# A change to a kernel

A Trainium2 kernel in raw Bass. Each change is traced through the code before it is run; then its result is given, and at the end why.

## The inputs

From the reference program:

~~~python
kernel_name = 'mk_flamingo_gated_d1_seqx_r4_97c036'
~~~

The reference program's inputs, by name, type and shape:

~~~text
x: float32 [2, 1024, 256]
ctx_1024: float32 [2, 77, 256]
mask_BxS2_bk0: bool [2, 77]
g_xattn: float32 [1]
g_ffn: float32 [1]
L0_xattn_Wq: float32 [256, 256]
L0_xattn_bq: float32 [256]
L0_xattn_Wk: float32 [512, 256]
L0_xattn_bk: float32 [512]
L0_xattn_Wfc: float32 [256, 256]
L0_xattn_bfc: float32 [256]
L0_ffn_k0: bool [512, 1024]
L0_ffn_k1: bool [1024, 1024]
L0_ffn_k2: bool [1024, 256]
L0_ffn_s0: float32 []
L0_ffn_s1: float32 []
L0_ffn_s2: float32 []
~~~

## The kernel

This version passes the check below. Parts that the changes do not touch are left out, as marked.

~~~python
from contextlib import ExitStack
import numpy as np
import concourse.bass as bass
from concourse import mybir
P = 128
B, S, D, L, H = 2, 1024, 256, 77, 1024
CHUNK = 512
NC = B * S // CHUNK
CB = S // CHUNK
T = CHUNK // P
KD = D // P
KH = H // P
BL = B * L
HB = 2 * KH
TB = 512 // D
HALVES = T // TB
HALF = CHUNK // HALVES
W1_BY_ACT = 3
WARM_UP = 9
NF = 4
N_SCALE = 2.0 ** 10
W0_SCALE = 2.0 ** -4
W1_SCALE = 2.0 ** -10
OUT_SCALE = 4.0 / (N_SCALE * W0_SCALE * W1_SCALE)
MASKED = -1e30
EPS = 1e-5
STAT_STEPS = 2
RSTD_STEPS = 5
QUERY_STEPS = STAT_STEPS + RSTD_STEPS
NORM_STEPS = 4 + STAT_STEPS + RSTD_STEPS
X1_STEP = 4
def flamingo_kernel(nc, x, xT, ctxT, wkT, wvT, wq, wfcT, bias_cols, bfc, mask, scalars, k0, k1, k2, out):
    f32, f16, u8, i32 = mybir.dt.float32, mybir.dt.float16, mybir.dt.uint8, mybir.dt.int32
    ALU, ACT, AX = mybir.AluOpType, mybir.ActivationFunctionType, mybir.AxisListType
    x_rows = x.rearrange("(c p t) d -> p c t d", c=NC, p=P)
    out_rows = out.rearrange("(c p t) d -> p c t d", c=NC, p=P)
    ctx = ExitStack()
    with ctx:
        def sb(name, shape, dt=f32):
            return ctx.enter_context(nc.sbuf_tensor(name, shape, dt))
        def sem(name):
            return ctx.enter_context(nc.semaphore(name))
        x_sb = sb("x_sb", [P, NC, T, D])
# ... lines 44 to 47 left out
        wq_sb = sb("wq_sb", [P, KD, D])
        wfcT_sb = sb("wfcT_sb", [P, KD, D])
        cols = sb("cols", [P, 6])
        bfc_sb = sb("bfc_sb", [L, D])
        mask_sb = sb("mask_sb", [P, BL], u8)
        scal = sb("scal", [P, 5])
        k0_sb = sb("k0_sb", [P, 2 * KD, H], u8)
        k1_sb = sb("k1_sb", [P, KH, H], u8)
# ... lines 56 to 62 left out
        ones = sb("ones", [P, P])
        wq_mean = sb("wq_mean", [P, 2, KD])
        wqc = sb("wqc", [P, KD, D])
        bq_wide = sb("bq_wide", [P, KD, P])
        KT = sb("KT", [P, B, KD, L])
        VT = sb("VT", [P, B, KD, L])
        warm_up = sb("warm_up", [P, 512], f16)
        G = sb("G", [P, KD, NC, L])
        key_bias = sb("key_bias", [P, NC, L])
# ... lines 72 to 87 left out
                self.wait_bearer = sb(f"{name}_wait_bearer", [P, 2])
                self.step = sem(f"{name}_step")
                self.std_done = sem(f"{name}_std_done")
        queries = Rows("queries", T)
        norms = [Rows(f"norms{h}", TB) for h in range(HALVES)]
        scores = sb("scores", [P, T, L])
        neg_max = sb("neg_max", [P, T])
        probs = sb("probs", [P, T, L])
        prob_sum = sb("prob_sum", [P, T])
        row_scale = sb("row_scale", [P, 2, T])
# ... lines 98 to 101 left out
        h2 = [sb(f"h2_{h}", [P, KH, CHUNK], f16) for h in ("hi", "lo")]
        hid = [ctx.enter_context(nc.psum_tensor(f"hid{i}", [P, 512], f32)) for i in range(NF)]
        aux = [ctx.enter_context(nc.psum_tensor(f"aux{i}", [P, 512], f32)) for i in range(4)]
        ps_K, ps_V, ps_G = (h[:, 0:L * KD].rearrange("p (a b) -> p a b", a=KD) for h in hid[0:3])
        ps_qb, ps_V2 = hid[3][:, 0:L], aux[2][0:L, 0:D]
        ps_scores, ps_probsT, ps_rows, ps_nT = ([aux[i], aux[j]] for i, j in ((0, 3), (1, 3), (2, 3), (0, 1)))
        ps_scores = [s[:, 0:TB * L].rearrange("p (t l) -> p t l", t=TB) for s in ps_scores]
        ps_rows = [s[:, :].rearrange("p (t d) -> p t d", t=TB) for s in ps_rows]
        ps_nT = [s[:, :].rearrange("p (k n) -> p k n", k=KD) for s in ps_nT]
        ctx_in, wk_in, wv_in, wq_in, wfc_in = sem("ctx_in"), sem("wk_in"), sem("wv_in"), sem("wq_in"), sem("wfc_in")
        cols_in, scal_in, mask_in, bfc_in = sem("cols_in"), sem("scal_in"), sem("mask_in"), sem("bfc_in")
        x_in = [sem(f"x_in{c}") for c in range(NC)]
        x_in_second = sem("x_in_second")
        xT_in = [sem(f"xT_in{h}") for h in range(HALVES)]
        k0_in, k1_in, k2_in = sem("k0_in"), [sem(f"k1_in{i}") for i in range(2)], sem("k2_in")
        ident_step = sem("ident_step")
        ones_set, warm_up_set = sem("ones_set"), sem("warm_up_set")
        setup_step = sem("setup_step")
        wqc_done, bq_wide_done = sem("wqc_done"), sem("bq_wide_done")
        K_mm, G_mm, qb_mm, V_mm, V2_mm = sem("K_mm"), sem("G_mm"), sem("qb_mm"), sem("V_mm"), sem("V2_mm")
        key_bias_done = sem("key_bias_done")
        KT_done, VT_done, G_done, V2_done = sem("KT_done"), sem("VT_done"), sem("G_done"), sem("V2_done")
        gates_done, weight_scale_done = sem("gates_done"), sem("weight_scale_done")
        W1_by_act_done = sem("W1_by_act_done")
        W0_parts_done, W0_done, W1_done, W2_done = (sem("W0_parts_done"), sem("W0_done"),
                                                     sem("W1_done"), sem("W2_done"))
# ... lines 128 to 136 left out
        both = range(HALVES)
        def tiles_of(h):
            return range(h * TB, (h + 1) * TB)
        def span(h):
            return slice(h * TB, (h + 1) * TB)
        def groups_before(c, part):
            return HB * part if part is not None else HB * c + HB
        def columns(part):
            return slice(0, CHUNK) if part is None else slice(part * HALF, (part + 1) * HALF)
        def at(tensor, c):
            return tensor[:, c] if isinstance(c, int) else tensor[:, bass.ds(c, 1)]
        @block.sync
        def _(sp):
            sp.dma_start(wq_sb[:], wq).then_inc(wq_in, 16)
            sp.dma_start(ctxT_sb[:], ctxT).then_inc(ctx_in, 16)
            sp.dma_start(wkT_sb[:], wkT).then_inc(wk_in, 16)
            sp.dma_start(wvT_sb[:], wvT).then_inc(wv_in, 16)
            sp.dma_start(x_sb[:, 0, span(0)], x_rows[:, 0, span(0)]).then_inc(x_in[0], 16)
            sp.dma_start(x_sb[:, 0, span(1)], x_rows[:, 0, span(1)]).then_inc(x_in_second, 16)
            sp.dma_start(xT_sb[:, 0], xT[:, 0, 0]).then_inc(xT_in[0], 16)
            sp.dma_start(wfcT_sb[:], wfcT).then_inc(wfc_in, 16)
            sp.dma_start(k0_sb[:], k0).then_inc(k0_in, 16)
            for i in range(2):
                part = slice(i * KH // 2, (i + 1) * KH // 2)
                sp.dma_start(k1_sb[:, part], k1[:, part]).then_inc(k1_in[i], 16)
            sp.dma_start(xT_sb[:, 1], xT[:, 0, 1]).then_inc(xT_in[1], 16)
            sp.dma_start(k2_sb[:], k2).then_inc(k2_in, 16)
            for c in range(1, NC):
                sp.dma_start(x_sb[:, c], x_rows[:, c]).then_inc(x_in[c], 16)
            def load_xT(c):
                for h in both:
                    sp.wait_ge(scores_mm[h], c)
                    sp.dma_start(xT_sb[:, h], xT[:, c, h] if isinstance(c, int) else xT[:, bass.ds(c, 1), h])\
                        .then_inc(xT_in[h], 16)
            def store(c):
                sp.wait_ge(rows_done, T * c + T)
                sp.dma_start(at(out_rows, c), at(x_sb, c)).then_inc(stored, 16)
            load_xT(1)
            store(0)
            with sp.Fori(1, NC - 1) as c:
                load_xT(c + 1)
                store(c)
            for t in range(T):
                sp.wait_ge(rows_done, T * (NC - 1) + t + 1)
                sp.dma_start(out_rows[:, NC - 1, t], x_sb[:, NC - 1, t]).then_inc(stored, 16)
            sp.wait_ge(stored, 16 * (NC - 1 + T))
        @block.gpsimd
        def _(pool):
            nc.gpsimd.memset(warm_up[:], 0.0).then_inc(warm_up_set, 1)
            pool.dma_start(cols[:], bias_cols).then_inc(cols_in, 16)
            pool.dma_start(scal[:], scalars.partition_broadcast(P)).then_inc(scal_in, 16)
            pool.dma_start(mask_sb[:], mask.partition_broadcast(P)).then_inc(mask_in, 16)
            pool.dma_start(bfc_sb[:], bfc.partition_broadcast(L)).then_inc(bfc_in, 16)
            nc.gpsimd.memset(ones[:], 1.0).then_inc(ones_set, 1)
            nc.gpsimd.memset(ident[:], 0.0).then_inc(ident_step, 1)
            pool.wait_ge(ident_step, 1)
            nc.gpsimd.affine_select(out=ident[:], in_=ident[:], compare_op=ALU.not_equal, fill=1.0, base=0,
                                    pattern=[[-1, P]], channel_multiplier=1).then_inc(ident_step, 1)
            pool.wait_ge(weight_scale_done, 1)
            pool.wait_ge(k0_in, 16)
            for i, part in enumerate((W0_top, W0_bottom)):
                nc.gpsimd.tensor_scalar(part[:], k0_sb[:, i * KD:(i + 1) * KD], weight_scale[:, i:i + 1], 0.0,
                                        ALU.mult, ALU.add).then_inc(W0_parts_done, 1)
            pool.wait_ge(W0_parts_done, 2)
            nc.gpsimd.tensor_tensor(W0[:], W0_top[:], W0_bottom[:], ALU.add).then_inc(W0_done, 1)
            for k in range(W1_BY_ACT, KH):
                if k in (W1_BY_ACT, KH // 2):
                    pool.wait_ge(k1_in[k // (KH // 2)], 16)
                nc.gpsimd.tensor_scalar(W1[:, k], k1_sb[:, k], weight_scale[:, 2:3], weight_scale[:, 3:4],
                                        ALU.mult, ALU.add).then_inc(W1_done, 1)
            pool.wait_ge(k2_in, 16)
            nc.gpsimd.tensor_scalar(W2[:], k2_sb[:], 2.0, -1.0, ALU.mult, ALU.add).then_inc(W2_done, 1)
        @block.scalar
        def _(act):
            act.preload_act_table(ACT.Sqrt)
            def root_queries(c):
                act.wait_ge(queries.step, QUERY_STEPS * c + STAT_STEPS + 1)
                nc.scalar.activation(queries.std[:], queries.var_eps[:], ACT.Sqrt).then_inc(queries.std_done, 1)
            def root_norms(c, halves):
                for h in halves:
                    act.wait_ge(norms[h].step, NORM_STEPS * (c + 1) - RSTD_STEPS + 1)
                    nc.scalar.activation(norms[h].std[:], norms[h].var_eps[:], ACT.Sqrt).then_inc(norms[h].std_done, 1)
            def exponentials(c, halves):
                for h in halves:
                    act.wait_ge(neg_max_done[h], c + 1)
                    for t in tiles_of(h):
                        nc.scalar.activation(probs[:, t], scores[:, t], ACT.Exp, bias=neg_max[:, t:t + 1], scale=1.0,
                                             accum_out=prob_sum[:, t:t + 1]).then_inc(probs_done[h], 1)
            def copy_probsT(c, halves):
                for h in halves:
                    act.wait_ge(probsT_mm[h], c + 1)
                    nc.scalar.activation(probsT[:, h * HALF:(h + 1) * HALF], ps_probsT[h][0:L, 0:HALF],
                                         ACT.Copy).then_inc(probsT_done[h], 1)
            def split_hi(c, halves):
                for h in halves:
                    act.wait_ge(nT_mm[h], c + 1)
                    nc.scalar.activation(nT[0][:, :, h * HALF:(h + 1) * HALF], ps_nT[h], ACT.Copy,
                                         scale=N_SCALE).then_inc(nT_hi_done[h], 1)
            def mlp(c, part, next_c, halves):
                tokens = columns(part)
                width = tokens.stop - tokens.start
                for n in range(HB):
                    h = (h1, h2)[n // KH][0]
                    act.wait_ge(hidden_mm, groups_before(c, part) + n + 1)
                    nc.scalar.activation(h[:, n % KH, tokens], hid[n % NF][:, 0:width], ACT.Relu).then_inc(hi_done, 1)
                    if halves and n == 7:
                        if part is None:
                            root_queries(next_c)
                        exponentials(next_c, halves)
                    if halves and n == 9:
                        copy_probsT(next_c, halves)
                    if halves and n == 12:
                        root_norms(next_c, halves)
                    if part == 0 and n == 14:
                        root_queries(c + 1)
                if halves:
                    split_hi(next_c, halves)
            def evacuate_K(b):
                act.wait_ge(K_mm, b + 1)
                for m in range(KD):
                    nc.scalar.activation(KT[:, b, m], ps_K[:, m], ACT.Identity,
                                         bias=cols[:, m:m + 1]).then_inc(KT_done, 1)
            def evacuate_G(b):
                act.wait_ge(G_mm, b + 1)
                for c in range(b * CB, (b + 1) * CB):
                    nc.scalar.activation(G[:, :, c], ps_G, ACT.Copy).then_inc(G_done, 1)
            def evacuate_V(b):
                act.wait_ge(V_mm, b + 1)
                for m in range(KD):
                    nc.scalar.activation(VT[:, b, m], ps_V[:, m], ACT.Identity,
                                         bias=cols[:, KD + m:KD + m + 1]).then_inc(VT_done, 1)
            def scale_W1(k):
                nc.scalar.activation(W1[:, k], k1_sb[:, k], ACT.Identity, bias=weight_scale[:, 3:4],
                                     scale=weight_scale[:, 2:3]).then_inc(W1_by_act_done, 1)
            act.wait_ge(cols_in, 16)
            evacuate_K(0)
            evacuate_V(0)
            evacuate_G(0)
            root_queries(0)
            act.preload_act_table(ACT.Exp)
            act.wait_ge(weight_scale_done, 1)
            act.wait_ge(k1_in[0], 16)
            for k in range(W1_BY_ACT - 1):
                scale_W1(k)
            exponentials(0, [0])
            act.wait_ge(scal_in, 16)
            nc.scalar.activation(gates[:], scal[:, 0:2], ACT.Tanh).then_inc(gates_done, 1)
            copy_probsT(0, [0])
            act.preload_act_table(ACT.Sqrt)
            scale_W1(W1_BY_ACT - 1)
            evacuate_K(1)
            evacuate_V(1)
            evacuate_G(1)
            root_norms(0, [0])
            split_hi(0, [0])
            mlp(0, 0, 0, [1])
            mlp(0, 1, 1, both)
            with act.Fori(1, NC - 1) as c:
                mlp(c, None, c + 1, both)
            mlp(NC - 1, None, None, [])
        @block.vector
        def _(dve):
            V = nc.vector
            def tile(c, t):
                return x_sb[:, c, t] if isinstance(c, int) else x_sb[:, bass.ds(c, 1), t]
            def statistics(c, rows):
                for r, base, tiles in rows:
                    for i, t in enumerate(tiles):
                        last = V.bn_stats(r.stats[:, i], tile(c, t))
                    last.then_inc(r.step, 1)
                for r, base, tiles in rows:
                    dve.wait_ge(r.step, base + 1)
                    V.tensor_copy(r.wait_bearer[:, 1:2], scal[:, 0:1])
                    for i, t in enumerate(tiles):
                        last = V.bn_aggr(r.mean_var[:, i], r.stats[:, i])
                    last.then_inc(r.step, 1)
            def row_rstd(c, rows):
                for r, base, _ in rows:
                    dve.wait_ge(r.step, base)
                    V.tensor_scalar(r.var_eps[:], r.mean_var[:, :, 1], EPS, None, ALU.add).then_inc(r.step, 1)
                for r, base, _ in rows:
                    dve.wait_ge(r.std_done, c + 1)
                    V.reciprocal(r.guess[:], r.std[:]).then_inc(r.step, 1)
                for r, base, _ in rows:
                    dve.wait_ge(r.step, base + 2)
                    V.tensor_tensor(r.newton[:, 0], r.guess[:], r.guess[:], ALU.mult).then_inc(r.step, 1)
                for r, base, _ in rows:
                    dve.wait_ge(r.step, base + 3)
                    V.scalar_tensor_tensor(r.newton[:, 1], r.newton[:, 0], -0.5, r.var_eps[:],
                                           ALU.mult, ALU.mult).then_inc(r.step, 1)
                for r, base, _ in rows:
                    dve.wait_ge(r.step, base + 4)
                    V.scalar_tensor_tensor(r.rstd[:], r.newton[:, 1], 1.5, r.guess[:],
                                           ALU.add, ALU.mult).then_inc(r.step, 1)
            def query_rstd(c):
                statistics(c, [(queries, QUERY_STEPS * c, range(T))])
                row_rstd(c, [(queries, QUERY_STEPS * c + STAT_STEPS, range(T))])
            def softmax_max(c, halves):
                dve.wait_ge(queries.step, QUERY_STEPS * (c + 1))
                for h in halves:
                    dve.wait_ge(scores_mm[h], c + 1)
                    for t in tiles_of(h):
                        last = V.scalar_tensor_tensor(scores[:, t], ps_scores[h][:, t - h * TB],
                                                      queries.rstd[:, t:t + 1], at(key_bias, c), ALU.mult, ALU.add)
                    last.then_inc(norms[h].step, 1)
                    dve.wait_ge(norms[h].step, NORM_STEPS * c + 1)
                    V.reduce_max(neg_max[:, span(h)], scores[:, span(h)], AX.X, negate=True).then_inc(neg_max_done[h], 1)
            def residual_and_norm(c, halves):
                base = NORM_STEPS * c
                for h in halves:
                    dve.wait_ge(probs_done[h], TB * c + TB)
                    V.reciprocal(row_scale[:, 0, span(h)], prob_sum[:, span(h)]).then_inc(norms[h].step, 1)
                for h in halves:
                    dve.wait_ge(norms[h].step, base + 2)
                    V.tensor_scalar(row_scale[:, 1, span(h)], row_scale[:, 0, span(h)], gate_x[:, bass.ds(c, 1)],
                                    None, ALU.mult).then_inc(norms[h].step, 1)
                for h in halves:
                    dve.wait_ge(norms[h].step, base + 3)
                    dve.wait_ge(values_mm[h], c + 1)
                    for t in tiles_of(h):
                        last = V.scalar_tensor_tensor(tile(c, t), ps_rows[h][:, t - h * TB], row_scale[:, 1, t:t + 1],
                                                      tile(c, t), ALU.mult, ALU.add)
                    last.then_inc(norms[h].step, 1)
                for h in halves:
                    dve.wait_ge(norms[h].step, base + X1_STEP)
                    V.tensor_copy(norms[h].wait_bearer[:, 0:1], scal[:, 0:1])
                statistics(c, [(norms[h], base + X1_STEP, tiles_of(h)) for h in halves])
                row_rstd(c, [(norms[h], base + X1_STEP + STAT_STEPS, tiles_of(h)) for h in halves])
                for h in halves:
                    dve.wait_ge(norms[h].step, base + NORM_STEPS)
                    for i, t in enumerate(tiles_of(h)):
                        V.tensor_scalar(xn[:, t], tile(c, t), norms[h].mean_var[:, i, 0:1], norms[h].rstd[:, i:i + 1],
                                        ALU.subtract, ALU.mult).then_inc(xn_done[h], 1)
            def split_lo(c, halves):
                for h in halves:
                    tokens = slice(h * HALF, (h + 1) * HALF)
                    dve.wait_ge(nT_hi_done[h], c + 1)
                    V.scalar_tensor_tensor(nT[1][:, :, tokens], ps_nT[h], N_SCALE, nT[0][:, :, tokens],
                                           ALU.mult, ALU.subtract).then_inc(nT_lo_done[h], 1)
            def mlp(c, part, next_c, halves):
                tokens = columns(part)
                width = tokens.stop - tokens.start
                for n in range(HB):
                    hi, lo = (h1, h2)[n // KH]
                    dve.wait_ge(hi_done, groups_before(c, part) + n + 1)
                    V.scalar_tensor_tensor(lo[:, n % KH, tokens], hid[n % NF][:, 0:width], 0.0, hi[:, n % KH, tokens],
                                           ALU.max, ALU.subtract).then_inc(lo_done, 1)
                    if halves and n == 7:
                        if part is None:
                            query_rstd(next_c)
                        softmax_max(next_c, halves)
                    if halves and n == 10:
                        residual_and_norm(next_c, halves)
                    if part == 0 and n == 13:
                        dve.wait_ge(x_in[c + 1], 16)
                        query_rstd(c + 1)
                if halves:
                    split_lo(next_c, halves)
                for h in both if part is None else [part]:
                    for i, t in enumerate(tiles_of(h)):
                        if halves:
                            if i == 0:
                                dve.wait_ge(rows_mm, HALVES * c + h + 1)
                            rows = ps_rows[h][:, i]
                        else:
                            dve.wait_ge(rows_mm, HALVES * c + t + 1)
                            rows = hid[t][:, 0:D]
                        V.scalar_tensor_tensor(tile(c, t), rows, out_gate[:, 2:3], tile(c, t),
                                               ALU.mult, ALU.add).then_inc(rows_done, 1)
            dve.wait_ge(scal_in, 16)
            V.tensor_scalar(signs[:, 0], scal[:, 2:4], 0.0, None, ALU.is_lt).then_inc(setup_step, 1)
            dve.wait_ge(setup_step, 1)
            V.scalar_tensor_tensor(signs[:, 1], scal[:, 2:4], 0.0, signs[:, 0],
                                   ALU.is_gt, ALU.subtract).then_inc(setup_step, 1)
            dve.wait_ge(setup_step, 2)
            V.tensor_scalar(weight_scale[:, 0:1], signs[:, 1, 0:1], 2 * W0_SCALE, None, ALU.mult)
            V.tensor_scalar(weight_scale[:, 1:2], signs[:, 1, 0:1], -2 * W0_SCALE, None, ALU.mult)
            V.tensor_scalar(weight_scale[:, 2:3], signs[:, 1, 1:2], 2 * W1_SCALE, None, ALU.mult)
            V.tensor_scalar(weight_scale[:, 3:4], signs[:, 1, 1:2], -W1_SCALE, None,
                            ALU.mult).then_inc(weight_scale_done, 1)
            dve.wait_ge(wq_in, 16)
            V.reduce_sum(wq_mean[:, 0], wq_sb[:], AX.X).then_inc(setup_step, 1)
            dve.wait_ge(setup_step, 3)
            V.tensor_scalar(wq_mean[:, 1], wq_mean[:, 0], -1.0 / D, None, ALU.mult).then_inc(setup_step, 1)
            dve.wait_ge(setup_step, 4)
            for k in range(KD):
                V.tensor_scalar(wqc[:, k], wq_sb[:, k], wq_mean[:, 1, k:k + 1], None,
                                ALU.add).then_inc(wqc_done, 1)
            dve.wait_ge(cols_in, 16)
            dve.wait_ge(ones_set, 1)
            for k in range(KD):
                V.tensor_scalar(bq_wide[:, k], ones[:], cols[:, 2 * KD + k:2 * KD + k + 1], None,
                                ALU.mult).then_inc(bq_wide_done, 1)
            dve.wait_ge(x_in[0], 16)
            dve.wait_ge(x_in_second, 16)
            query_rstd(0)
            def add_mask(b):
                dve.wait_ge(qb_mm, b + 1)
                for c in range(b * CB, (b + 1) * CB):
                    V.scalar_tensor_tensor(key_bias[:, c], mask_sb[:, b * L:(b + 1) * L], MASKED, ps_qb,
                                           ALU.mult, ALU.add).then_inc(key_bias_done, 1)
            def evacuate_V2(b):
                dve.wait_ge(V2_mm, b + 1)
                for c in range(b * CB, (b + 1) * CB):
                    V.tensor_tensor(V2[:, c], ps_V2, bfc_sb[:], ALU.add).then_inc(V2_done, 1)
            dve.wait_ge(mask_in, 16)
            add_mask(0)
            dve.wait_ge(key_bias_done, CB)
            softmax_max(0, [0])
            dve.wait_ge(bfc_in, 16)
            evacuate_V2(0)
            V.tensor_tensor(signs[:, 2], signs[:, 1], scal[:, 2:4], ALU.mult).then_inc(setup_step, 1)
            V.tensor_reduce(all_masked[:, 0], mask_sb[:].rearrange("p (b l) -> p b l", b=B), AX.X,
                            ALU.min).then_inc(setup_step, 1)
            dve.wait_ge(setup_step, 6)
            V.scalar_tensor_tensor(out_gate[:, 0:1], signs[:, 2, 0:1], OUT_SCALE, signs[:, 2, 1:2],
                                   ALU.mult, ALU.mult).then_inc(setup_step, 1)
            V.tensor_scalar(all_masked[:, 1], all_masked[:, 0], -1.0, 1.0, ALU.mult, ALU.add).then_inc(setup_step, 1)
            dve.wait_ge(setup_step, 8)
            V.tensor_tensor(out_gate[:, 1:2], out_gate[:, 0:1], scal[:, 4:5], ALU.mult).then_inc(setup_step, 1)
            V.reciprocal(all_masked[:, 2], all_masked[:, 1]).then_inc(setup_step, 1)
# ... lines 458 to 460 left out
            V.tensor_tensor(out_gate[:, 2:3], out_gate[:, 1:2], gates[:, 1:2], ALU.mult)
            dve.wait_ge(setup_step, 11)
            for c in range(NC):
                last = V.tensor_tensor(gate_x[:, c:c + 1], all_masked[:, 3, c // CB:c // CB + 1], gates[:, 0:1],
                                       ALU.add)
            last.then_inc(setup_step, 1)
            dve.wait_ge(setup_step, 12)
            residual_and_norm(0, [0])
            add_mask(1)
            evacuate_V2(1)
            split_lo(0, [0])
            mlp(0, 0, 0, [1])
            dve.wait_ge(key_bias_done, NC)
            mlp(0, 1, 1, both)
            for c in range(2, NC):
                dve.wait_ge(x_in[c], 16)
            with dve.Fori(1, NC - 1) as c:
                mlp(c, None, c + 1, both)
            mlp(NC - 1, None, None, [])
        @block.tensor
        def _(pe):
# ... lines 482 to 496 left out
            def attend_values(c, halves):
                for h in halves:
                    pe.wait_ge(probsT_done[h], c + 1)
                    for i, t in enumerate(tiles_of(h)):
                        last = nc.tensor.matmul(ps_rows[h][:, i], probsT[:, t * P:(t + 1) * P], at(V2, c),
                                                start=True, stop=True)
                    last.then_inc(values_mm[h], 1)
            def transpose_xn(c, halves):
                for h in halves:
                    pe.wait_ge(xn_done[h], TB * c + TB)
                    for k in range(KD):
                        for i, t in enumerate(tiles_of(h)):
                            last = nc.tensor.transpose(ps_nT[h][:, k, i * P:(i + 1) * P], xn[:, t, k * P:(k + 1) * P],
                                                       ident[:])
                    last.then_inc(nT_mm[h], 1)
            def mlp(c, part, next_c, halves):
                before, tokens = groups_before(c, part), columns(part)
                width = tokens.stop - tokens.start
                own = both if part is None else [part]
                for m in range(KH):
                    if m >= NF:
                        pe.wait_ge(lo_done, before + m - NF + 1)
                    for i, ready in enumerate((nT_hi_done, nT_lo_done)):
                        if m == 0:
                            for h in own:
                                pe.wait_ge(ready[h], c + 1)
                        for k in range(KD):
                            last = nc.tensor.matmul(hid[m % NF][:, 0:width], W0[:, k, m * P:(m + 1) * P],
                                                    nT[i][:, k, tokens],
                                                    start=(k == 0 and i == 0), stop=(k == KD - 1 and i == 1))
                    last.then_inc(hidden_mm, 1)
                if halves:
                    query_scores(next_c, halves)
                if part == 0:
                    pe.wait_ge(W1_by_act_done, W1_BY_ACT)
                    pe.wait_ge(W1_done, KH - W1_BY_ACT)
                for m in range(KH):
                    if halves and m == 2:
                        transpose_probs(next_c, halves)
                    if halves and m == 3:
                        attend_values(next_c, halves)
                    pe.wait_ge(lo_done, before + KH + m - NF + 1)
                    for i, ready in enumerate((hi_done, lo_done)):
                        for k in range(KH):
                            if m == 0:
                                pe.wait_ge(ready, before + k + 1)
                            last = nc.tensor.matmul(hid[m % NF][:, 0:width], W1[:, k, m * P:(m + 1) * P],
                                                    h1[i][:, k, tokens],
                                                    start=(k == 0 and i == 0), stop=(k == KH - 1 and i == 1))
                    last.then_inc(hidden_mm, 1)
                if halves:
                    transpose_xn(next_c, halves)
                if part == 0:
                    pe.wait_ge(W2_done, 1)
                if not halves:
                    pe.wait_ge(lo_done, before + HB - NF + 1)
                for h in own:
                    for j, t in enumerate(tiles_of(h)):
                        rows = ps_rows[h][:, j] if halves else hid[t][:, 0:D]
                        for i, ready in enumerate((hi_done, lo_done)):
                            for k in range(KH):
                                if t == own[0] * TB:
                                    pe.wait_ge(ready, before + KH + k + 1)
                                last = nc.tensor.matmul(rows, h2[i][:, k, t * P:(t + 1) * P], W2[:, k],
                                                        start=(k == 0 and i == 0), stop=(k == KH - 1 and i == 1))
                        if not halves or j == TB - 1:
                            last.then_inc(rows_mm, 1)
            def product(dst, lhsT, rhs):
                for k in range(KD):
                    last = nc.tensor.matmul(dst, lhsT(k), rhs(k), start=(k == 0), stop=(k == KD - 1))
                return last
# ... lines 568 to 577 left out
            def fold_keys(b):
                pe.wait_ge(KT_done, KD * (b + 1))
                for m in range(KD):
                    last = product(ps_G[:, m], lambda k: wqc[:, k, m * P:(m + 1) * P], lambda k: KT[:, b, k])
                last.then_inc(G_mm, 1)
                product(ps_qb, lambda k: bq_wide[:, k], lambda k: KT[:, b, k]).then_inc(qb_mm, 1)
            def fold_values(b):
                pe.wait_ge(VT_done, KD * (b + 1))
                product(ps_V2, lambda k: VT[:, b, k], lambda k: wfcT_sb[:, k]).then_inc(V2_mm, 1)
            pe.wait_ge(warm_up_set, 1)
            for _ in range(WARM_UP):
# ... lines 589 to 602 left out
            transpose_probs(0, [0])
            pe.wait_ge(V2_done, CB)
            attend_values(0, [0])
            project_K(1)
            project_V(1)
            pe.wait_ge(G_done, CB)
            pe.wait_ge(key_bias_done, CB)
            fold_keys(1)
            pe.wait_ge(norms[0].step, X1_STEP)
            fold_values(1)
            transpose_xn(0, [0])
            pe.wait_ge(key_bias_done, NC)
            pe.wait_ge(V2_done, NC)
            pe.wait_ge(G_done, NC)
            pe.wait_ge(W0_done, 1)
            mlp(0, 0, 0, [1])
            mlp(0, 1, 1, both)
# ... lines 620 to 622 left out
def kernel(**inputs):
# ... lines 624 to 626 left out
    def tiles(m):
        return np.ascontiguousarray(m.reshape(m.shape[0] // P, P, m.shape[1]).transpose(1, 0, 2))
# ... lines 629 to 635 left out
        "wq": tiles(a["L0_xattn_Wq"]),
# ... lines 637 to 643 left out
        "k1": tiles(a["L0_ffn_k1"]),
# ... lines 645 to 648 left out
    args = [nc.dram_tensor(n, v.shape, mybir.dt.from_np(v.dtype), kind="ExternalInput").ap()
            for n, v in arrays.items()]
    out = nc.dram_tensor("out", (B * S, D), mybir.dt.float32, kind="ExternalOutput").ap()
# ... lines 652 to 655 left out
~~~

## The check

Each version is built for the chip and then run in the instruction-level simulator with its race detector on. The run must end, and the outputs must be finite and agree with the reference within bounds. A version can fail by a data race, a semaphore race, a deadlock, NaN or inf, wrong values, a read of memory that it has not written, or a refusal by the build. The simulator fills memory that was never written with NaN and refuses most reads of bytes that still belong to an earlier tile.

## Change 1, to the kernel above

~~~diff
--- before.py
+++ after.py
@@ -15,8 +15,8 @@
 TB = 512 // D
 HALVES = T // TB
 HALF = CHUNK // HALVES
-W1_BY_ACT = 3
-WARM_UP = 9
+W1_BY_ACT = 4
+WARM_UP = 7
 NF = 4
 N_SCALE = 2.0 ** 10
 W0_SCALE = 2.0 ** -4
@@ -88,7 +88,7 @@
                 self.wait_bearer = sb(f"{name}_wait_bearer", [P, 2])
                 self.step = sem(f"{name}_step")
                 self.std_done = sem(f"{name}_std_done")
-        queries = Rows("queries", T)
+        queries = [Rows(f"queries{h}", TB) for h in range(HALVES)]
         norms = [Rows(f"norms{h}", TB) for h in range(HALVES)]
         scores = sb("scores", [P, T, L])
         neg_max = sb("neg_max", [P, T])
@@ -102,8 +102,9 @@
         h2 = [sb(f"h2_{h}", [P, KH, CHUNK], f16) for h in ("hi", "lo")]
         hid = [ctx.enter_context(nc.psum_tensor(f"hid{i}", [P, 512], f32)) for i in range(NF)]
         aux = [ctx.enter_context(nc.psum_tensor(f"aux{i}", [P, 512], f32)) for i in range(4)]
-        ps_K, ps_V, ps_G = (h[:, 0:L * KD].rearrange("p (a b) -> p a b", a=KD) for h in hid[0:3])
-        ps_qb, ps_V2 = hid[3][:, 0:L], aux[2][0:L, 0:D]
+        ps_K, ps_V = (h[:, 0:L * KD].rearrange("p (a b) -> p a b", a=KD) for h in hid[0:2])
+        ps_G = [h[:, 0:L * KD].rearrange("p (a b) -> p a b", a=KD) for h in (hid[2], aux[0])]
+        ps_qb, ps_V2 = [h[:, 0:L] for h in (hid[3], aux[1])], aux[2][0:L, 0:D]
         ps_scores, ps_probsT, ps_rows, ps_nT = ([aux[i], aux[j]] for i, j in ((0, 3), (1, 3), (2, 3), (0, 1)))
         ps_scores = [s[:, 0:TB * L].rearrange("p (t l) -> p t l", t=TB) for s in ps_scores]
         ps_rows = [s[:, :].rearrange("p (t d) -> p t d", t=TB) for s in ps_rows]
@@ -147,19 +148,18 @@
             return tensor[:, c] if isinstance(c, int) else tensor[:, bass.ds(c, 1)]
         @block.sync
         def _(sp):
-            sp.dma_start(wq_sb[:], wq).then_inc(wq_in, 16)
             sp.dma_start(ctxT_sb[:], ctxT).then_inc(ctx_in, 16)
             sp.dma_start(wkT_sb[:], wkT).then_inc(wk_in, 16)
+            sp.dma_start(wq_sb[:], wq).then_inc(wq_in, 16)
             sp.dma_start(wvT_sb[:], wvT).then_inc(wv_in, 16)
             sp.dma_start(x_sb[:, 0, span(0)], x_rows[:, 0, span(0)]).then_inc(x_in[0], 16)
-            sp.dma_start(x_sb[:, 0, span(1)], x_rows[:, 0, span(1)]).then_inc(x_in_second, 16)
             sp.dma_start(xT_sb[:, 0], xT[:, 0, 0]).then_inc(xT_in[0], 16)
             sp.dma_start(wfcT_sb[:], wfcT).then_inc(wfc_in, 16)
             sp.dma_start(k0_sb[:], k0).then_inc(k0_in, 16)
-            for i in range(2):
-                part = slice(i * KH // 2, (i + 1) * KH // 2)
-                sp.dma_start(k1_sb[:, part], k1[:, part]).then_inc(k1_in[i], 16)
+            sp.dma_start(k1_sb[:, 0:KH // 2], k1[:, 0:KH // 2]).then_inc(k1_in[0], 16)
+            sp.dma_start(x_sb[:, 0, span(1)], x_rows[:, 0, span(1)]).then_inc(x_in_second, 16)
             sp.dma_start(xT_sb[:, 1], xT[:, 0, 1]).then_inc(xT_in[1], 16)
+            sp.dma_start(k1_sb[:, KH // 2:], k1[:, KH // 2:]).then_inc(k1_in[1], 16)
             sp.dma_start(k2_sb[:], k2).then_inc(k2_in, 16)
             for c in range(1, NC):
                 sp.dma_start(x_sb[:, c], x_rows[:, c]).then_inc(x_in[c], 16)
@@ -192,6 +192,11 @@
             pool.wait_ge(ident_step, 1)
             nc.gpsimd.affine_select(out=ident[:], in_=ident[:], compare_op=ALU.not_equal, fill=1.0, base=0,
                                     pattern=[[-1, P]], channel_multiplier=1).then_inc(ident_step, 1)
+            pool.wait_ge(cols_in, 16)
+            pool.wait_ge(ones_set, 1)
+            for k in range(KD):
+                nc.gpsimd.tensor_scalar(bq_wide[:, k], ones[:], cols[:, 2 * KD + k:2 * KD + k + 1], 0.0,
+                                        ALU.mult, ALU.add).then_inc(bq_wide_done, 1)
             pool.wait_ge(weight_scale_done, 1)
             pool.wait_ge(k0_in, 16)
             for i, part in enumerate((W0_top, W0_bottom)):
@@ -209,9 +214,11 @@
         @block.scalar
         def _(act):
             act.preload_act_table(ACT.Sqrt)
-            def root_queries(c):
-                act.wait_ge(queries.step, QUERY_STEPS * c + STAT_STEPS + 1)
-                nc.scalar.activation(queries.std[:], queries.var_eps[:], ACT.Sqrt).then_inc(queries.std_done, 1)
+            def root_queries(c, halves):
+                for h in halves:
+                    act.wait_ge(queries[h].step, QUERY_STEPS * c + STAT_STEPS + 1)
+                    nc.scalar.activation(queries[h].std[:], queries[h].var_eps[:],
+                                         ACT.Sqrt).then_inc(queries[h].std_done, 1)
             def root_norms(c, halves):
                 for h in halves:
                     act.wait_ge(norms[h].step, NORM_STEPS * (c + 1) - RSTD_STEPS + 1)
@@ -239,16 +246,18 @@
                     h = (h1, h2)[n // KH][0]
                     act.wait_ge(hidden_mm, groups_before(c, part) + n + 1)
                     nc.scalar.activation(h[:, n % KH, tokens], hid[n % NF][:, 0:width], ACT.Relu).then_inc(hi_done, 1)
+                    if halves and part is None and n == 6:
+                        root_queries(next_c, halves)
                     if halves and n == 7:
-                        if part is None:
-                            root_queries(next_c)
                         exponentials(next_c, halves)
                     if halves and n == 9:
                         copy_probsT(next_c, halves)
-                    if halves and n == 12:
+                    if halves and n == 11:
                         root_norms(next_c, halves)
-                    if part == 0 and n == 14:
-                        root_queries(c + 1)
+                    if part == 0 and n == 12:
+                        evacuate_G(1)
+                    if part == 0 and n == 15:
+                        root_queries(c + 1, both)
                 if halves:
                     split_hi(next_c, halves)
             def evacuate_K(b):
@@ -259,7 +268,7 @@
             def evacuate_G(b):
                 act.wait_ge(G_mm, b + 1)
                 for c in range(b * CB, (b + 1) * CB):
-                    nc.scalar.activation(G[:, :, c], ps_G, ACT.Copy).then_inc(G_done, 1)
+                    nc.scalar.activation(G[:, :, c], ps_G[b], ACT.Copy).then_inc(G_done, 1)
             def evacuate_V(b):
                 act.wait_ge(V_mm, b + 1)
                 for m in range(KD):
@@ -272,23 +281,24 @@
             evacuate_K(0)
             evacuate_V(0)
             evacuate_G(0)
-            root_queries(0)
+            root_queries(0, [0])
             act.preload_act_table(ACT.Exp)
-            act.wait_ge(weight_scale_done, 1)
-            act.wait_ge(k1_in[0], 16)
-            for k in range(W1_BY_ACT - 1):
-                scale_W1(k)
             exponentials(0, [0])
             act.wait_ge(scal_in, 16)
             nc.scalar.activation(gates[:], scal[:, 0:2], ACT.Tanh).then_inc(gates_done, 1)
             copy_probsT(0, [0])
             act.preload_act_table(ACT.Sqrt)
-            scale_W1(W1_BY_ACT - 1)
+            act.wait_ge(weight_scale_done, 1)
+            act.wait_ge(k1_in[0], 16)
+            scale_W1(0)
+            root_norms(0, [0])
+            root_queries(0, [1])
             evacuate_K(1)
             evacuate_V(1)
-            evacuate_G(1)
-            root_norms(0, [0])
+            scale_W1(1)
             split_hi(0, [0])
+            for k in range(2, W1_BY_ACT):
+                scale_W1(k)
             mlp(0, 0, 0, [1])
             mlp(0, 1, 1, both)
             with act.Fori(1, NC - 1) as c:
@@ -306,42 +316,45 @@
                     last.then_inc(r.step, 1)
                 for r, base, tiles in rows:
                     dve.wait_ge(r.step, base + 1)
-                    V.tensor_copy(r.wait_bearer[:, 1:2], scal[:, 0:1])
+                    V.tensor_copy(r.wait_bearer[:, 1:2], r.stats[:, 0, 0:1])
                     for i, t in enumerate(tiles):
                         last = V.bn_aggr(r.mean_var[:, i], r.stats[:, i])
                     last.then_inc(r.step, 1)
+            def variance(c, rows):
+                statistics(c, rows)
+                for r, base, _ in rows:
+                    dve.wait_ge(r.step, base + STAT_STEPS)
+                    V.tensor_scalar(r.var_eps[:], r.mean_var[:, :, 1], EPS, None, ALU.add).then_inc(r.step, 1)
             def row_rstd(c, rows):
-                for r, base, _ in rows:
-                    dve.wait_ge(r.step, base)
-                    V.tensor_scalar(r.var_eps[:], r.mean_var[:, :, 1], EPS, None, ALU.add).then_inc(r.step, 1)
                 for r, base, _ in rows:
                     dve.wait_ge(r.std_done, c + 1)
                     V.reciprocal(r.guess[:], r.std[:]).then_inc(r.step, 1)
                 for r, base, _ in rows:
-                    dve.wait_ge(r.step, base + 2)
+                    dve.wait_ge(r.step, base + STAT_STEPS + 2)
                     V.tensor_tensor(r.newton[:, 0], r.guess[:], r.guess[:], ALU.mult).then_inc(r.step, 1)
                 for r, base, _ in rows:
-                    dve.wait_ge(r.step, base + 3)
+                    dve.wait_ge(r.step, base + STAT_STEPS + 3)
                     V.scalar_tensor_tensor(r.newton[:, 1], r.newton[:, 0], -0.5, r.var_eps[:],
                                            ALU.mult, ALU.mult).then_inc(r.step, 1)
                 for r, base, _ in rows:
-                    dve.wait_ge(r.step, base + 4)
+                    dve.wait_ge(r.step, base + STAT_STEPS + 4)
                     V.scalar_tensor_tensor(r.rstd[:], r.newton[:, 1], 1.5, r.guess[:],
                                            ALU.add, ALU.mult).then_inc(r.step, 1)
-            def query_rstd(c):
-                statistics(c, [(queries, QUERY_STEPS * c, range(T))])
-                row_rstd(c, [(queries, QUERY_STEPS * c + STAT_STEPS, range(T))])
+            def query_rows(c, halves):
+                return [(queries[h], QUERY_STEPS * c, tiles_of(h)) for h in halves]
+            def norm_rows(c, halves):
+                return [(norms[h], NORM_STEPS * c + X1_STEP, tiles_of(h)) for h in halves]
             def softmax_max(c, halves):
-                dve.wait_ge(queries.step, QUERY_STEPS * (c + 1))
-                for h in halves:
+                for h in halves:
+                    dve.wait_ge(queries[h].step, QUERY_STEPS * (c + 1))
                     dve.wait_ge(scores_mm[h], c + 1)
                     for t in tiles_of(h):
                         last = V.scalar_tensor_tensor(scores[:, t], ps_scores[h][:, t - h * TB],
-                                                      queries.rstd[:, t:t + 1], at(key_bias, c), ALU.mult, ALU.add)
+                                                      queries[h].rstd[:, t - h * TB:t - h * TB + 1], at(key_bias, c), ALU.mult, ALU.add)
                     last.then_inc(norms[h].step, 1)
                     dve.wait_ge(norms[h].step, NORM_STEPS * c + 1)
                     V.reduce_max(neg_max[:, span(h)], scores[:, span(h)], AX.X, negate=True).then_inc(neg_max_done[h], 1)
-            def residual_and_norm(c, halves):
+            def residual(c, halves):
                 base = NORM_STEPS * c
                 for h in halves:
                     dve.wait_ge(probs_done[h], TB * c + TB)
@@ -359,11 +372,12 @@
                     last.then_inc(norms[h].step, 1)
                 for h in halves:
                     dve.wait_ge(norms[h].step, base + X1_STEP)
-                    V.tensor_copy(norms[h].wait_bearer[:, 0:1], scal[:, 0:1])
-                statistics(c, [(norms[h], base + X1_STEP, tiles_of(h)) for h in halves])
-                row_rstd(c, [(norms[h], base + X1_STEP + STAT_STEPS, tiles_of(h)) for h in halves])
-                for h in halves:
-                    dve.wait_ge(norms[h].step, base + NORM_STEPS)
+                    V.tensor_copy(norms[h].wait_bearer[:, 0:1], row_scale[:, 1, h * TB:h * TB + 1])
+                variance(c, norm_rows(c, halves))
+            def normalise(c, halves):
+                row_rstd(c, norm_rows(c, halves))
+                for h in halves:
+                    dve.wait_ge(norms[h].step, NORM_STEPS * (c + 1))
                     for i, t in enumerate(tiles_of(h)):
                         V.tensor_scalar(xn[:, t], tile(c, t), norms[h].mean_var[:, i, 0:1], norms[h].rstd[:, i:i + 1],
                                         ALU.subtract, ALU.mult).then_inc(xn_done[h], 1)
@@ -381,15 +395,24 @@
                     dve.wait_ge(hi_done, groups_before(c, part) + n + 1)
                     V.scalar_tensor_tensor(lo[:, n % KH, tokens], hid[n % NF][:, 0:width], 0.0, hi[:, n % KH, tokens],
                                            ALU.max, ALU.subtract).then_inc(lo_done, 1)
+                    if halves and part is None and n == 5:
+                        variance(next_c, query_rows(next_c, halves))
                     if halves and n == 7:
                         if part is None:
-                            query_rstd(next_c)
+                            row_rstd(next_c, query_rows(next_c, halves))
                         softmax_max(next_c, halves)
                     if halves and n == 10:
-                        residual_and_norm(next_c, halves)
+                        residual(next_c, halves)
+                    if halves and n == 12:
+                        normalise(next_c, halves)
                     if part == 0 and n == 13:
+                        add_mask(1)
+                        evacuate_V2(1)
+                    if part == 0 and n == 14:
                         dve.wait_ge(x_in[c + 1], 16)
-                        query_rstd(c + 1)
+                        variance(c + 1, query_rows(c + 1, both))
+                    if part == 0 and n == 15:
+                        row_rstd(c + 1, query_rows(c + 1, both))
                 if halves:
                     split_lo(next_c, halves)
                 for h in both if part is None else [part]:
@@ -403,37 +426,32 @@
                             rows = hid[t][:, 0:D]
                         V.scalar_tensor_tensor(tile(c, t), rows, out_gate[:, 2:3], tile(c, t),
                                                ALU.mult, ALU.add).then_inc(rows_done, 1)
+            dve.wait_ge(wq_in, 16)
+            V.reduce_sum(wq_mean[:, 0], wq_sb[:], AX.X).then_inc(setup_step, 1)
+            dve.wait_ge(setup_step, 1)
+            V.tensor_scalar(wq_mean[:, 1], wq_mean[:, 0], -1.0 / D, None, ALU.mult).then_inc(setup_step, 1)
+            dve.wait_ge(setup_step, 2)
+            for k in range(KD):
+                V.tensor_scalar(wqc[:, k], wq_sb[:, k], wq_mean[:, 1, k:k + 1], None,
+                                ALU.add).then_inc(wqc_done, 1)
+            dve.wait_ge(x_in[0], 16)
+            variance(0, query_rows(0, [0]))
             dve.wait_ge(scal_in, 16)
             V.tensor_scalar(signs[:, 0], scal[:, 2:4], 0.0, None, ALU.is_lt).then_inc(setup_step, 1)
-            dve.wait_ge(setup_step, 1)
+            dve.wait_ge(setup_step, 3)
             V.scalar_tensor_tensor(signs[:, 1], scal[:, 2:4], 0.0, signs[:, 0],
                                    ALU.is_gt, ALU.subtract).then_inc(setup_step, 1)
-            dve.wait_ge(setup_step, 2)
+            dve.wait_ge(setup_step, 4)
             V.tensor_scalar(weight_scale[:, 0:1], signs[:, 1, 0:1], 2 * W0_SCALE, None, ALU.mult)
             V.tensor_scalar(weight_scale[:, 1:2], signs[:, 1, 0:1], -2 * W0_SCALE, None, ALU.mult)
             V.tensor_scalar(weight_scale[:, 2:3], signs[:, 1, 1:2], 2 * W1_SCALE, None, ALU.mult)
             V.tensor_scalar(weight_scale[:, 3:4], signs[:, 1, 1:2], -W1_SCALE, None,
                             ALU.mult).then_inc(weight_scale_done, 1)
-            dve.wait_ge(wq_in, 16)
-            V.reduce_sum(wq_mean[:, 0], wq_sb[:], AX.X).then_inc(setup_step, 1)
-            dve.wait_ge(setup_step, 3)
-            V.tensor_scalar(wq_mean[:, 1], wq_mean[:, 0], -1.0 / D, None, ALU.mult).then_inc(setup_step, 1)
-            dve.wait_ge(setup_step, 4)
-            for k in range(KD):
-                V.tensor_scalar(wqc[:, k], wq_sb[:, k], wq_mean[:, 1, k:k + 1], None,
-                                ALU.add).then_inc(wqc_done, 1)
-            dve.wait_ge(cols_in, 16)
-            dve.wait_ge(ones_set, 1)
-            for k in range(KD):
-                V.tensor_scalar(bq_wide[:, k], ones[:], cols[:, 2 * KD + k:2 * KD + k + 1], None,
-                                ALU.mult).then_inc(bq_wide_done, 1)
-            dve.wait_ge(x_in[0], 16)
-            dve.wait_ge(x_in_second, 16)
-            query_rstd(0)
+            row_rstd(0, query_rows(0, [0]))
             def add_mask(b):
                 dve.wait_ge(qb_mm, b + 1)
                 for c in range(b * CB, (b + 1) * CB):
-                    V.scalar_tensor_tensor(key_bias[:, c], mask_sb[:, b * L:(b + 1) * L], MASKED, ps_qb,
+                    V.scalar_tensor_tensor(key_bias[:, c], mask_sb[:, b * L:(b + 1) * L], MASKED, ps_qb[b],
                                            ALU.mult, ALU.add).then_inc(key_bias_done, 1)
             def evacuate_V2(b):
                 dve.wait_ge(V2_mm, b + 1)
@@ -445,6 +463,8 @@
             softmax_max(0, [0])
             dve.wait_ge(bfc_in, 16)
             evacuate_V2(0)
+            dve.wait_ge(x_in_second, 16)
+            variance(0, query_rows(0, [1]))
             V.tensor_tensor(signs[:, 2], signs[:, 1], scal[:, 2:4], ALU.mult).then_inc(setup_step, 1)
             V.tensor_reduce(all_masked[:, 0], mask_sb[:].rearrange("p (b l) -> p b l", b=B), AX.X,
                             ALU.min).then_inc(setup_step, 1)
@@ -465,9 +485,9 @@
                                        ALU.add)
             last.then_inc(setup_step, 1)
             dve.wait_ge(setup_step, 12)
-            residual_and_norm(0, [0])
-            add_mask(1)
-            evacuate_V2(1)
+            residual(0, [0])
+            normalise(0, [0])
+            row_rstd(0, query_rows(0, [1]))
             split_lo(0, [0])
             mlp(0, 0, 0, [1])
             dve.wait_ge(key_bias_done, NC)
@@ -527,23 +547,32 @@
                     last.then_inc(hidden_mm, 1)
                 if halves:
                     query_scores(next_c, halves)
-                if part == 0:
-                    pe.wait_ge(W1_by_act_done, W1_BY_ACT)
-                    pe.wait_ge(W1_done, KH - W1_BY_ACT)
                 for m in range(KH):
                     if halves and m == 2:
                         transpose_probs(next_c, halves)
                     if halves and m == 3:
                         attend_values(next_c, halves)
+                    if part == 0 and m == 4:
+                        fold_keys(1)
+                        fold_values(1)
                     pe.wait_ge(lo_done, before + KH + m - NF + 1)
                     for i, ready in enumerate((hi_done, lo_done)):
                         for k in range(KH):
                             if m == 0:
                                 pe.wait_ge(ready, before + k + 1)
+                            if part == 0 and m == 0 and i == 0:
+                                if k < W1_BY_ACT:
+                                    pe.wait_ge(W1_by_act_done, k + 1)
+                                else:
+                                    pe.wait_ge(W1_done, k - W1_BY_ACT + 1)
                             last = nc.tensor.matmul(hid[m % NF][:, 0:width], W1[:, k, m * P:(m + 1) * P],
                                                     h1[i][:, k, tokens],
                                                     start=(k == 0 and i == 0), stop=(k == KH - 1 and i == 1))
                     last.then_inc(hidden_mm, 1)
+                if part == 0:
+                    pe.wait_ge(key_bias_done, NC)
+                    pe.wait_ge(G_done, NC)
+                    pe.wait_ge(V2_done, NC)
                 if halves:
                     transpose_xn(next_c, halves)
                 if part == 0:
@@ -578,9 +607,9 @@
             def fold_keys(b):
                 pe.wait_ge(KT_done, KD * (b + 1))
                 for m in range(KD):
-                    last = product(ps_G[:, m], lambda k: wqc[:, k, m * P:(m + 1) * P], lambda k: KT[:, b, k])
+                    last = product(ps_G[b][:, m], lambda k: wqc[:, k, m * P:(m + 1) * P], lambda k: KT[:, b, k])
                 last.then_inc(G_mm, 1)
-                product(ps_qb, lambda k: bq_wide[:, k], lambda k: KT[:, b, k]).then_inc(qb_mm, 1)
+                product(ps_qb[b], lambda k: bq_wide[:, k], lambda k: KT[:, b, k]).then_inc(qb_mm, 1)
             def fold_values(b):
                 pe.wait_ge(VT_done, KD * (b + 1))
                 product(ps_V2, lambda k: VT[:, b, k], lambda k: wfcT_sb[:, k]).then_inc(V2_mm, 1)
@@ -605,15 +634,8 @@
             attend_values(0, [0])
             project_K(1)
             project_V(1)
-            pe.wait_ge(G_done, CB)
-            pe.wait_ge(key_bias_done, CB)
-            fold_keys(1)
-            pe.wait_ge(norms[0].step, X1_STEP)
-            fold_values(1)
             transpose_xn(0, [0])
-            pe.wait_ge(key_bias_done, NC)
-            pe.wait_ge(V2_done, NC)
-            pe.wait_ge(G_done, NC)
+            pe.wait_ge(VT_done, KD * B)
             pe.wait_ge(W0_done, 1)
             mlp(0, 0, 0, [1])
             mlp(0, 1, 1, both)
~~~

### Trace

1. Hunks in order.
 - `W1_BY_ACT` 3→4, `WARM_UP` 9→7.
 - `queries` becomes two `Rows` of TB=2.
 - `ps_G[b]` is hid[2]/aux[0], `ps_qb[b]` hid[3]/aux[1]; `ps_V2` stays in aux[2].
 - SP: input loads reordered.
 - Pool: builds `bq_wide` (from DVE).
 - ACT: `root_queries` per half and moved; `root_norms` at n=11; `evacuate_G(1)` at n=12 of part 0; startup reordered.
 - DVE: `variance`, `row_rstd`, `residual`, `normalise` split; bearers read other sources; `setup_step` renumbered; `add_mask(1)`, `evacuate_V2(1)` at n=13 of part 0.
 - PE: W1 waits per k; second batch's folds at m=4 of layer two; waits moved after that loop; startup waits replaced by `VT_done`.

2. Constants: NC=4, CB=2, KD=2, KH=8, HB=16, T=4, HALVES=2. With `W1_BY_ACT`=4 Pool runs k=4..7; `k in (4, 4)` waits `k1_in[1]`, which covers exactly rows 4–7. ACT scales 0–3 after `k1_in[0]` and `weight_scale_done`. PE at m=0, i=0 waits `W1_by_act_done` 1..4, then `W1_done` 1..4. Every slice is waited for before its first read; later m reuse them.

3. Does `bq_wide` on Pool have its sources? `cols_in` 16 and `ones_set` 1 are waited for first. Operands are SBUF, with a [P,1] scalar and two ops as in the W0 code. The Trainium skill warns that a Pool instruction reading partitions that a different Pool core wrote needs a semaphore wait on the producer; `ones_set` gives such a wait here. The KD increments of `bq_wide_done` keep their total; the PE's wait is in a part left out.

4. Step counts. For queries at c=0: bn_stats 1, bn_aggr 2, var_eps 3, reciprocal 4, newton 5, 6, rstd 7. `row_rstd` waits base+4, base+5, base+6, with base no longer including STAT_STEPS, so the numbers match. ACT waits 7c+3. At c=1 base is 7, ACT waits 10, softmax waits 14. For norms at c=0: scores 1, reciprocal 2, scale 3, x1 4, stats 5, aggr 6, var_eps 7, ..., rstd 11. ACT waits 11−5+1=7; normalise waits 11. Same arithmetic at c=2 in the loop: 33.

5. Bearers: `r.stats[:, 0, 0:1]` is read after base+1; `row_scale[:, 1, ...]` was written under step base+3, already waited. The first `variance` runs before the `scal_in` wait, and its bearer no longer reads `scal`, so nothing unwritten is read.

6. `setup_step`: reduce 1, mean 2 (waited before wqc), sign test 3, signs 4, product and all_masked 5–6. The retained waits 6, 8, 11, 12 still line up. The lines 458–460 are left out, but their counts start from the same totals.

7. Half indices: `queries[h].rstd[:, t - h*TB]` gives columns 0,1 for t=2,3. Half 1 of chunk 0: `variance(0, [1])` follows `x_in_second`; `row_rstd` waits `std_done` 1 from `root_queries(0, [1])`. Softmax for half 1 runs at n=7 of part 0, after that. At n=14/15 queries for chunk 1 overwrite; the reader is earlier on DVE and DVE has since waited for its `norms[h].step` increment, and `std_done` closed ACT's earlier read of `var_eps`.

8. Startup cycle? ACT evacuates K, V, G of batch 0, then waits queries[0] step 3; DVE has issued that before `scal_in`, needing only wq and x. wqc also precedes. DVE's `row_rstd` gets its std, then add_mask and softmax; exponentials, `copy_probsT` and attend follow. ACT then scales W1[0] (DMA only) and waits norms step 7, which `residual(0, [0])` supplies. `root_queries(0, [1])` needs a variance earlier on DVE. PE issues `project_K(1)`, `project_V(1)` before blocking on xn. No cycle appears in the printed lines.

9. Startup PSUM after the removed waits. Transpose into aux[0] waits `xn_done[0]` 2, downstream of the softmax read there. Then PE waits `VT_done` 4 and writes hid[0..3] with no lo_done wait. hid[1]: V(1) evacuated. hid[2]: G(0) evacuated earlier on ACT than V(1). hid[3]: add_mask(0) precedes DVE's `key_bias_done` wait, softmax and everything upstream of xn.

10. Is hid[0] safe without a direct `KT_done` 4 wait? The two K(1) activations precede the V(1) ones on ACT, which the Trainium skill's PSUM page calls strict FIFO. Back-to-back ACTIVATEs overlap by about 93 ns, so this deserves a look: the V increments come from later work of one pipeline, each of the same [P,77] size with a bias pointer. The fourth VT increment is two full activations behind the last K read. K's read of the bank is therefore over. It is an indirect ordering, since `KT_done` 4 itself is only waited in `fold_keys(1)`.

11. Folds at m=4 of part 0. aux[0]: last readers split_hi/split_lo of half 0; PE waited `nT_hi_done[0]` and `nT_lo_done[0]` at m=0. aux[1]: probsT copy of half 0, waited by `attend_values(0, [0])`. aux[2]: ps_rows[0] read by `residual`, which must reach step X1 before xn, so the dropped X1 wait is implied by `xn_done`. Meanwhile half 1 uses aux[3] only, so no bank is shared. The folds lie between complete hid groups, in other banks, so their start flags disturb no open accumulation.

12. Exit from the aux use: `key_bias_done` 4 precedes transpose_xn into aux[1]; `V2_done` 4 precedes row outputs in aux[2]; `G_done` 4 precedes chunk 1 scores in aux[0]. All three waits stand before `transpose_xn(0, [1])`.

13. Can those waits hang? ACT's n=12 needs hidden group 13 (m=4), issued after both folds. DVE's n=13 needs m=5, whose gate is lo_done 10. m=7 needs lo_done 12, that is n=11. At n=10 DVE needs attend at m=3, which needs the probsT copy at ACT n=9 (hidden 10, m=1). ACT n=11 needs norms step 7 from DVE n=10; DVE n=12 then gets the std. DVE n=14 gives variance, ACT n=15 roots, DVE n=15 finishes. No cycle.

14. Fori trips c=1, 2: variance at DVE n=5, root at ACT n=6, `row_rstd` at n=7, then exponentials at ACT n=7. Forward only. Chunk 2 needs batch 1's G, V2 and key_bias; the first two are waited by PE in part 0, the last by DVE between the mlps. The last chunk has empty halves and skips all of it. x chunks 2, 3 are waited before the loop.

15. The DMA reorder keeps each load's own semaphore and region, and the two k1 halves still cover 0–3 and 4–7.

16. Weighing: no step leaves a fault. The riskiest new access is PE's first write to hid[0] after K(1), closed by `pe.wait_ge(VT_done, KD * B)` through ACT's queue order; next is the aux[0..2] reuse, closed by the three waits after layer two. Unseen lines of the projections leave some doubt. The forecast is a pass.

Verdict before the run: it passes the check (chance of passing: 83 in 100).

### Result

The version passed the check.

## Why change 1 passed

A near version failed with a data race:

~~~text
RaceCondition: Single-core race (core 0)
READ(scal) without proper synchronization with prior op WRITE(scal) that updates scal_in to 16, but this READ only waited on scal_in >= 0. The prior op is SDMA packets on SWDGE queue 0 (qPoolDynamic) engines 0,1,2,3,4,5,6,7,8,9,10,11,12,13,14,15 (#1 on engine 0).
Prior Instruction I-124 :  PL DMACopy out=[dt.float32@scal_set:[[5, 128], [1, 5]]] in=[dt.float32@scalars_set:[[0, 128], [1, 5]]] queue=qPoolDynamic mode=Copy oob_is_err=True cce_op=AluOpType.bypass single_packet=False ant_dge_precooked=False  update:S[scal_in]+=16
[cut]
~~~

From that version to this one:

~~~diff
--- before.py
+++ after.py
@@ -317,5 +317,5 @@
                 for r, base, tiles in rows:
                     dve.wait_ge(r.step, base + 1)
-                    V.tensor_copy(r.wait_bearer[:, 1:2], scal[:, 0:1])
+                    V.tensor_copy(r.wait_bearer[:, 1:2], r.stats[:, 0, 0:1])
                     for i, t in enumerate(tiles):
                         last = V.bn_aggr(r.mean_var[:, i], r.stats[:, i])
@@ -373,5 +373,5 @@
                 for h in halves:
                     dve.wait_ge(norms[h].step, base + X1_STEP)
-                    V.tensor_copy(norms[h].wait_bearer[:, 0:1], scal[:, 0:1])
+                    V.tensor_copy(norms[h].wait_bearer[:, 0:1], row_scale[:, 1, h * TB:h * TB + 1])
                 variance(c, norm_rows(c, halves))
             def normalise(c, halves):
~~~

The easiest place to break was the start of the vector queue. The change moves `variance(0, query_rows(0, [0]))` ahead of `dve.wait_ge(scal_in, 16)`, and `variance` calls `statistics`, whose bearer copy runs before `bn_aggr`. In the old kernel that copy read `scal[:, 0:1]`, protected because `query_rstd(0)` stood after the `scal_in` wait on the same queue. Here it reads `r.stats[:, 0, 0:1]`, written by `bn_stats` and covered by `dve.wait_ge(r.step, base + 1)`.

The near version kept `scal[:, 0:1]`. Its message names a READ of `scal` that waited only for `scal_in >= 0`, against I-124, the Pool-queue DMA that raises `scal_in` by 16. The reader's line is cut off; it is likely the copy into `wait_bearer[:, 1:2]` in that first `variance`. The other substitution, in `residual`, does not bear on this: its first call comes after the `scal_in` wait.

The rule is the message's, and the Trainium skill says the same of DMA: only the full count of 16 shows that the data has landed.

On a chip. No chip run of this version is shown, and a pass in the simulator leaves that open.

The trace in hindsight. The forecast was right. Step 5 decided it: it saw that the first `variance` precedes the `scal_in` wait and that its bearer "no longer reads `scal`". Step 16 ranked the hid[0] write and the aux reuse higher; the bearer was the place where the near version failed.

Step 8 is false in "ACT then scales W1[0] (DMA only)": ACT also waits `weight_scale_done` 1, raised by DVE. DVE raises it before `row_rstd(0, query_rows(0, [0]))`, so no cycle follows. The other counts recompute as written, among them lo_done 10 and 12, and norms steps 7, 11 and 33.

Steps 3 and 8 rest partly on left-out PE lines, as step 16 admits for the projections. The pass settles those doubts for the simulator only.

To carry over. When a block moves ahead of a semaphore wait on its queue, check every operand inside its helpers, even a copy that seems to serve only ordering, for one whose load that wait alone covered.
